# A change to a kernel

A Trainium2 kernel in raw Bass. Each change is traced through the code before it is run; then its result is given, and at the end why.

## The inputs

From the reference program:

~~~python
kernel_name = 'mk_gnn_resnorm_d2_gnn_r32_f093d8'
~~~

The reference program's inputs, by name, type and shape:

~~~text
x: float32 [50000, 128]
src: int32 [75000]
dst: int32 [75000]
L0_gnn_Wl0: float32 [128, 128]
L0_gnn_Wr0: float32 [128, 128]
L0_gnn_att0: float32 [128]
L0_gnn_b0: float32 [128]
L0_gnn_Wl1: float32 [128, 128]
L0_gnn_Wr1: float32 [128, 128]
L0_gnn_att1: float32 [128]
L0_gnn_b1: float32 [128]
L0_gnn_Wl2: float32 [128, 128]
L0_gnn_Wr2: float32 [128, 128]
L0_gnn_att2: float32 [128]
L0_gnn_b2: float32 [128]
L1_gnn_W1: float32 [128, 128]
L1_gnn_b1: float32 [128]
L1_gnn_WA: float32 [128, 128]
L1_gnn_WB: float32 [4, 128]
L1_gnn_W2: float32 [128, 256]
L1_gnn_b2: float32 [128]
~~~

## The kernel

This version passes the check below. Parts that the changes do not touch are left out, as marked.

~~~python
import concourse.bass as bass
from concourse import mybir
from contextlib import ExitStack
F32 = mybir.dt.float32
I32 = mybir.dt.int32
ALU = mybir.AluOpType
ACT = mybir.ActivationFunctionType
AX = mybir.AxisListType
P = 128
D = 128
N = 50000
E = 75000
MIX = 4
K = 8
COLS = -(-E // (P * 2 * K)) * 2 * K
CHUNKS = COLS // K
# ... lines 17 to 23 left out
TAIL = N - P * NJ
BIG = 1.0e30
SKIP = 65536.0
PAIRS = COLS // 2
KP = K // 2
# ... lines 29 to 32 left out
SLOPE = 0.2
class Chain:
    def __init__(self, eng, sem):
        self.eng, self.sem, self.n = eng, sem, 0
    def link(self, ins):
        self.n += 1
        ins.then_inc(self.sem, 1)
        self.eng.wait_ge(self.sem, self.n)
    def mark(self, ins):
        self.n += 1
        ins.then_inc(self.sem, 1)
        return self.n
    def after(self, n):
        if n is not None:
            self.eng.wait_ge(self.sem, n)
    def settle(self):
        self.eng.wait_ge(self.sem, self.n)
    def restart(self):
        self.eng.sem_inc(self.sem, 1)
# ... lines 52 to 54 left out
def run_bodies(eng, count, body):
    body(0, first=True, last=False)
    with eng.Fori(1, count - 1, 1) as i:
        body(i, first=False, last=False)
    body(count - 1, first=False, last=True)
def build(nc, t, out):
    ctx = ExitStack()
    with ctx:
        def sb(name, shape, dt=F32):
            return ctx.enter_context(nc.sbuf_tensor(name, shape, dt))
        def sem(name):
            return ctx.enter_context(nc.semaphore(name))
# ... lines 67 to 80 left out
        wat = sb("wat", [P, D])
        wbt = sb("wbt", [P, MIX])
        w2t = sb("w2t", [P, 2, D])
        b1_col = sb("b1_col", [P, 1])
        edge_dst = sb("edge_dst", [P, COLS + 2])
# ... lines 86 to 93 stand in the diff
        head = sb("head", [P, COLS])
        count = sb("count", [P, COLS + 1])
        inv_count = sb("inv_count", [P, COLS])
        first_node = sb("first_node", [P, 1], I32)
        own_row = sb("own_row", [P, 1], I32)
        fix_idx = sb("fix_idx", [P, 1], I32)
# ... lines 100 to 104 left out
        with ExitStack() as scope:
            edge_in = scope.enter_context(nc.sbuf_tensor("edge_in", [P, COLS + 2], I32))
            src_in = scope.enter_context(nc.sbuf_tensor("src_in", [P, COLS], I32))
# ... lines 108 to 112 left out
            both, only, dst_diff, pair_dst = (scope.enter_context(nc.sbuf_tensor(name, [P, PAIRS], F32))
                                              for name in ("both", "only", "dst_diff", "pair_dst"))
# ... lines 115 to 129 left out
            with nc.Block() as block:
# ... lines 131 to 152 left out
                def _(act):
                    with nc.allow_non_contiguous_dma(reason="biases, a word for each partition"):
                        for l in range(3):
                            act.dma_start(wlr[:, l, 0:D], t[f"L0_gnn_Wl{l}"]).then_inc(weights_in, 16)
                            act.dma_start(wlr[:, l, D:2 * D], t[f"L0_gnn_Wr{l}"]).then_inc(weights_in, 16)
                            act.dma_start(att[:, l, :], t[f"L0_gnn_att{l}"].unsqueeze(0).broadcast_to([P, D])).then_inc(weights_in, 16)
                            act.dma_start(gat_bias[:, l:l + 1], t[f"L0_gnn_b{l}"].unsqueeze(1)).then_inc(weights_in, 16)
                        act.dma_start(b1_col[:, :], t["L1_gnn_b1"].unsqueeze(1)).then_inc(weights_in, 16)
                    act.dma_start(b2_rows[:, :], t["L0_gnn_b2"].unsqueeze(0).broadcast_to([P, D])).then_inc(weights_in, 16)
                    act.dma_start(ob_rows[:, :], t["L1_gnn_b2"].unsqueeze(0).broadcast_to([P, D])).then_inc(weights_in, 16)
# ... lines 163 to 186 left out
                @block.vector
                def _(dve):
                    chain = Chain(dve, setup_chain)
                    dve.memset(edge_in[:, :], N).then_inc(padded, 1)
                    dve.memset(src_in[:, :], 0).then_inc(padded, 1)
# ... lines 192 to 203 stand in the diff
                    chain.link(dve.tensor_tensor(wide[:, :], here, after, ALU.is_equal))
                    chain.link(dve.scalar_tensor_tensor(scatter_idx[:, :], wide[:, :], SKIP, here, ALU.mult, ALU.add))
                    chain.link(dve.tensor_copy(first_dst[:, :], edge_dst[:, 1:2]))
                    chain.link(dve.tensor_scalar(wide[:, :], wide[:, :], -1.0, 1.0, ALU.mult, ALU.add))
                    chain.link(dve.scalar_tensor_tensor(head[:, :], here, first_dst[:, 0:1], wide[:, :], ALU.is_equal, ALU.mult))
                    chain.link(dve.tensor_reduce(small[:, 0:1], head[:, :], AX.X, ALU.add))
                    chain.link(dve.tensor_scalar(small[:, 1:2], small[:, 0:1], -SKIP, SKIP, ALU.mult, ALU.add))
                    chain.mark(dve.tensor_tensor(fix_idx[:, :], first_dst[:, :], small[:, 1:2], ALU.add))
                    chain.mark(dve.tensor_scalar(first_node[:, :], first_dst[:, :], float(N - 1), None, ALU.min))
                    def pairs(ap):
# ... lines 214 to 224 stand in the diff
                    dve.wait_ge(consts_made, 4)
                    chain.link(dve.tensor_reduce(small[:, 2:3], tri[:, :], AX.X, ALU.add))
                    chain.link(dve.tensor_scalar(small[:, 3:4], small[:, 2:3], 2.0, float(DUMP), ALU.mult, ALU.add))
# ... lines 228 to 233 stand in the diff
                    chain.link(dve.tensor_tensor(only[:, :], head_a, head_b, ALU.add))
                    chain.link(dve.tensor_scalar(both[:, :], both[:, :], -1.0, 1.0, ALU.mult, ALU.add))
                    chain.link(dve.tensor_tensor(only[:, :], only[:, :], both[:, :], ALU.mult))
                    chain.link(dve.tensor_scalar(dst_diff[:, :], pair_dst[:, :], -1.0, small[:, 4:5], ALU.mult, ALU.add))
                    chain.link(dve.tensor_tensor(dst_diff[:, :], dst_diff[:, :], only[:, :], ALU.mult))
                    chain.mark(dve.tensor_tensor(pair_idx[:, :], pair_dst[:, :], dst_diff[:, :], ALU.add))
                    chain.link(dve.tensor_reduce(small[:, 5:6], only[:, :], AX.X, ALU.add))
# ... lines 241 to 245 left out
                    chain.link(dve.tensor_tensor_scan(count[:, 1:COLS + 1], cont[:, :], wide[:, :], 0.0, ALU.mult, ALU.add))
# ... lines 247 to 259 left out
                    chain.settle()
        tables = [t["x"]] + gat_table
        signals = GatSignals(lambda name: sem(f"gat_{name}"))
        for l in range(3):
            with ExitStack() as scope:
                gat_layer(nc, scope, signals, l, tables[l], tables[l + 1], wlr[:, l, :], att[:, l, :],
                          gat_bias[:, l - 1:l] if l else None,
                          dict(ident=ident, ones=ones, gather_idx=gather_idx, inherit=inherit, pen=pen, mult=mult, head=head, first_node=first_node,
                               own_row=own_row, pair_idx=pair_idx, pick=pick,
# ... lines 269 to 272 left out
        with ExitStack() as scope:
            mixing_pass(nc, scope, hidden, agg_table,
                        dict(ident=ident, gather_idx=gather_idx, scatter_idx=scatter_idx, cont=cont,
# ... lines 276 to 280 left out
def gather(pool, dst, table, idx):
    return pool.indirect_dma_start(dst, None, table[:, :], bass.IndirectOffsetOnAxis(ap=idx, axis=0))
def scatter(pool, table, idx, rows):
    return pool.indirect_dma_start(table[:, :], bass.IndirectOffsetOnAxis(ap=idx, axis=0), rows, None,
                                   bounds_check=N - 1, oob_is_err=False)
def scatter_block(pool, table, idx, rows):
    return pool.indirect_dma_start(table[:, :], bass.IndirectOffsetOnAxis(ap=idx, axis=0), rows, None)
class GatSignals:
    def __init__(self, sem):
        self.seed_gathered = sem("seed_gathered")
        self.seed_turned = sem("seed_turned")
        self.seed_evacuated = sem("seed_evacuated")
        self.seed_projected = sem("seed_projected")
        self.idx_staged = sem("idx_staged")
        self.gathered = [sem(f"gathered{s}") for s in range(2)]
        self.turned = sem("turned")
# ... lines 297 to 303 stand in the diff
        self.part_ready = sem("part_ready")
        self.outs_ready = sem("outs_ready")
        self.scattered = sem("scattered")
        self.chain = sem("chain")
        self.pool_passed = sem("pool_passed")
        self.dve_passed = sem("dve_passed")
# ... lines 310 to 312 left out
        self.fix_pe = sem("fix_pe")
        self.fix_act = sem("fix_act")
def gat_layer(nc, scope, sg, l, table_in, table_out, w, att_rows, bias, c):
    def sb(name, shape, dt=F32):
        return scope.enter_context(nc.sbuf_tensor(f"g{l}_{name}", shape, dt))
    def ps(name):
        return scope.enter_context(nc.psum_tensor(f"g{l}_{name}", [P, 512], F32))
# ... lines 320 to 326 stand in the diff
    grown = sb("grown", [P, 2 * K])
    inv_sum = sb("inv_sum", [P, K])
    old_share = [sb(f"old_share{s}", [P, K]) for s in range(2)]
# ... lines 330 to 341 stand in the diff
    diag = sb("diag", [P, 2 * P])
    share = sb("share", [P, P + 1])
    share_t = sb("share_t", [P, P])
    fixed = sb("fixed", [P, D])
    st = sb("st", [P, 8])
# ... lines 347 to 350 left out
    BODIES = CHUNKS // 2
    DONE, TURNS = l * CHUNKS, l * BODIES
    STAGED = l * (CHUNKS // 4 * 4 + 4)
    with nc.Block() as block:
        @block.gpsimd
        def _(pool):
            gather(pool, rows[1][:, 0, :], table_in, c["first_node"][:, 0:1]).then_inc(sg.seed_gathered, 16)
            pool.wait_ge(sg.idx_staged, STAGED + 1)
            scatter(pool, table_out, c["fix_idx"][:, 0:1], fixed[:, :]).then_inc(sg.fix_scattered, 16)
            def step(v):
                if v.live(0):
                    n, s, r = v.chunk(0), v.slot(0, 2), v.slot(0, 4)
                    if not isinstance(n, int) or n >= 2:
                        pool.wait_ge(sg.turned, (n + (DONE - 1)) * 2)
                    elif n == 1:
                        pool.wait_ge(sg.seed_turned, l + 1)
                    pool.wait_ge(sg.idx_staged, n + (STAGED + 1))
                    pool.sem_inc(sg.pool_passed, 1)
                if v.live(4):
                    pool.wait_ge(sg.outs_ready, v.chunk(4) + (DONE + 1))
                    pool.sem_inc(sg.pool_passed, 1)
                    if isinstance(v.chunk(4), int) and v.chunk(4) == 0:
                        pool.wait_ge(sg.fix_scattered, 16 * (2 * l + 1))
                for j in range(KP):
                    if v.live(4):
                        n, s = v.chunk(4), v.slot(4, 2)
                        if not (isinstance(n, int) and n == 0 and j == 0):
                            pool.wait_ge(sg.scattered, n * (16 * KP) + (DONE * KP + j) * 16)
                            pool.sem_inc(sg.pool_passed, 1)
                        scatter_block(pool, table_out, sidx[s][:, j:j + 1],
                                      blocks[s][:, j, :, :].rearrange("p a d -> p (a d)")).then_inc(sg.scattered, 16)
                    if v.live(0):
                        s, r = v.slot(0, 2), v.slot(0, 4)
                        for k in (2 * j, 2 * j + 1):
                            gather(pool, rows[s][:, k, :], table_in, gidx[r][:, k:k + 1]).then_inc(sg.gathered[s], 16)
            pipeline(pool, CHUNKS, 4, 4, 4, step)
            pool.wait_ge(sg.scattered, 16 * KP * (DONE + CHUNKS))
        @block.tensor
        def _(pe):
            pe.wait_ge(sg.seed_gathered, 16 * (l + 1))
            pe.transpose(ps_b[0][:, 0:P], rows[1][:, 0, :], c["ident"][:, :]).then_inc(sg.seed_turned, 1)
            pe.wait_ge(sg.seed_evacuated, l + 1)
            pe.matmul(ps_b[0][:, P:2 * P], rows_t[0][:, 0:P], w[:, D:2 * D], start=True, stop=True).then_inc(sg.seed_projected, 1)
            def body(i, first, last):
                for s in range(2):
                    n = i * 2 + s
                    at = n + DONE
                    pe.wait_ge(sg.gathered[s], (i + (TURNS + 1)) * (16 * K))
                    for h in range(2):
                        if not (first and s == 0):
                            pe.wait_ge(sg.evacuated, at * 2 - 1 + h)
                        for k in range(4):
                            ins = pe.transpose(ps_t[h][:, k * P:(k + 1) * P], rows[s][:, 4 * h + k, :], c["ident"][:, :])
                        ins.then_inc(sg.turned, 1)
                    for j in range(4):
                        if j % 2 == 0:
                            pe.wait_ge(sg.evacuated, at * 2 + 1 + j // 2)
                        if not (first and s == 0):
                            pe.wait_ge(sg.xlr_ready, at * 4 - 3 + j)
                        for k in range(2):
                            kk = (2 * j + k) % 4
                            ins = pe.matmul(ps_x[j][:, k * 2 * D:(k + 1) * 2 * D],
                                            rows_t[j // 2][:, kk * P:(kk + 1) * P], w, start=True, stop=True)
                        ins.then_inc(sg.projected, 1)
            run_bodies(pe, BODIES, body)
        @block.scalar
        def _(act):
            act.wait_ge(sg.seed_turned, l + 1)
            activate(act, rows_t[0][:, 0:P], ps_b[0][:, 0:P]).then_inc(sg.seed_evacuated, 1)
            def evacuate(n, s, full):
                for h in range(2):
                    act.wait_ge(sg.turned, (n + DONE) * 2 + 1 + h)
                    if full:
                        act.wait_ge(sg.projected, (n + DONE) * 4 - 2 + 2 * h)
                    elif h == 0:
                        act.wait_ge(sg.seed_projected, l + 1)
                    activate(act, rows_t[h][:, :], ps_t[h][:, :]).then_inc(sg.evacuated, 1)
                for j in range(4):
                    act.wait_ge(sg.projected, (n + DONE) * 4 + 1 + j)
                    act.activation(xlr[s][:, 2 * j:2 * j + 2, :], ps_x[j][:, :].rearrange("p (a b) -> p a b", a=2),
                                   ACT.Copy).then_inc(sg.xlr_ready, 1)
            evacuate(0, 0, False)
            def body(i, first, last):
                for s in range(2):
# ... lines 435 to 442 stand in the diff
                    act.activation(grown[:, :], drop[:, :], ACT.Exp).then_inc(sg.grown_ready, 1)
                    for k in range(K):
                        act.wait_ge(sg.share_ready, at + 1)
                        act.activation(part[:, k, :], xlr[s][:, k, 0:D], ACT.Copy,
                                       scale=new_share[:, k:k + 1]).then_inc(sg.part_ready, 1)
            run_bodies(act, BODIES, body)
        @block.vector
        def _(dve):
# ... lines 451 to 507 stand in the diff
                new_chunk, old_chunk = v.live(0), v.live(1)
# ... lines 509 to 602 stand in the diff
                done.clear()
            pipeline(dve, CHUNKS, 4, 1, 4, step, settle)
            dve.wait_ge(sg.outs_ready, DONE + CHUNKS)
    with nc.Block() as block:
# ... lines 607 to 614 left out
        def _(dve):
# ... lines 616 to 619 left out
            chain.settle()
# ... lines 621 to 625 left out
            dve.wait_ge(sg.fix_pe, 3 * l + 1)
            chain.link(dve.tensor_tensor(share[:, 0:P], ps_b[1][:, 0:P], c["take_pen"][:, :], ALU.add))
# ... lines 628 to 630 left out
            chain.settle()
            dve.tensor_scalar(share[:, 0:P], share[:, 0:P], top, None, ALU.subtract).then_inc(sg.fix_dve, 1)
            dve.wait_ge(sg.fix_act, l + 1)
            chain.mark(dve.tensor_tensor(share[:, 0:P], share[:, 0:P], ps_b[1][:, P:2 * P], ALU.mult))
# ... lines 635 to 641 left out
            dve.wait_ge(sg.fix_pe, 3 * l + 2)
            dve.tensor_copy(share_t[:, :], ps_b[0][:, 0:P]).then_inc(sg.fix_dve, 1)
            dve.wait_ge(sg.fix_pe, 3 * l + 3)
            dve.wait_ge(sg.fix_gathered, 16 * (l + 1))
            dve.scalar_tensor_tensor(fixed[:, :], fixed[:, :], own_share, ps_b[1][:, 2 * P:3 * P],
# ... lines 647 to 652 left out
        @block.tensor
        def _(pe):
            pe.wait_ge(sg.fix_dve, 5 * l + 1)
            pe.matmul(ps_b[1][:, 0:2 * P], c["ones"][:, :], diag[:, :], start=True, stop=True).then_inc(sg.fix_pe, 1)
# ... lines 657 to 663 stand in the diff
    def chunk(self, lag):
        return self.i * self.unroll + (self.u - lag)
    def slot(self, lag, ring):
        return (self.u - lag) % ring
    def turn(self, lag, ring):
        return self.i * (self.unroll // ring) + (self.u - lag) // ring
    def live(self, lag):
        n = self.chunk(lag)
        return not isinstance(n, int) or 0 <= n < self.total
def pipeline(eng, total, unroll, lags, ring, step, after=None):
    first = -(-(lags + ring) // unroll)
    last = total // unroll
    def group(i, steps):
        for u in range(steps):
            step(Step(i, u, unroll, total))
        if after:
            after()
    for i in range(first):
        group(i, unroll)
    with eng.Fori(first, last, 1) as i:
        group(i, unroll)
    for v in range(last * unroll, total + lags, unroll):
        group(v // unroll, min(unroll, total + lags - v))
def wait(eng, sem, value):
    if not isinstance(value, int) or value > 0:
        eng.wait_ge(sem, value)
def is_tail(n):
    return isinstance(n, int) and n == NCHUNKS
def node_cols(n):
    return 1 if is_tail(n) else KN
def node_rows(table, n, store=False):
    if is_tail(n):
        lo = N - TAIL if store else N - P
        return table[lo:N, :].rearrange("(p j) d -> p j d", j=1)
    return table[0:P * NJ, :].rearrange("(p j) d -> p j d", p=P)[:, bass.ds(n * KN, KN), :]
def store_lo(n):
    return P - TAIL if is_tail(n) else 0
class RowNorm:
# ... lines 702 to 719 left out
    def squares(self, act, v, lag=0):
# ... lines 721 to 723 left out
        for j in range(k):
            ins = act.activation(self.sq[:, r, j, :], self.rows[r][:, j, :], ACT.Square,
                                 bias=self.neg_mean[r][:, j:j + 1], accum_out=self.sq_sum[r][:, j:j + 1])
        ins.then_inc(self.sq_ready, 1)
# ... lines 728 to 737 left out
    def normalise(self, dve, chain, v):
        n, r, k = v.chunk(2), v.slot(2, self.ring), node_cols(v.chunk(2))
        dve.wait_ge(self.rstd_ready, n + 1)
        for j in range(k):
            ins = dve.tensor_scalar(self.rows[r][:, j, :], self.rows[r][:, j, :], self.neg_mean[r][:, j:j + 1],
                                    self.rstd[r][:, j:j + 1], ALU.add, ALU.mult)
            if j < k - 1:
                chain.mark(ins)
        chain.settle()
        ins.then_inc(self.y_ready, 1)
def node_pass_hidden(nc, scope, x, gat_out, normed, hidden, c):
    def sb(name, shape, dt=F32):
        return scope.enter_context(nc.sbuf_tensor(f"nh_{name}", shape, dt))
    def ps(name):
        return scope.enter_context(nc.psum_tensor(f"nh_{name}", [P, 512], F32))
    def sem(name):
        return scope.enter_context(nc.semaphore(f"nh_{name}"))
    R = 8
# ... lines 756 to 763 left out
    ps_y, ps_h, ps_b = ([ps(f"{name}{s}") for s in range(2)] for name in ("ps_y", "ps_h", "ps_b"))
# ... lines 765 to 776 left out
    chain_sem = sem("chain")
    with nc.Block() as block:
# ... lines 779 to 800 left out
        def _(pool):
            pool.memset(norm.half[:, :], -0.5).then_inc(biased, 1)
            pool.wait_ge(biased, 1)
            def step(v):
                if v.live(0):
                    n, r, k = v.chunk(0), v.slot(0, L), node_cols(v.chunk(0))
                    pool.wait_ge(loaded[r], (v.turn(0, L) + 1) * 32)
                    pool.tensor_tensor(g_in[r][:, 0:k, :], g_in[r][:, 0:k, :],
                                       c["b2_rows"][:, :].unsqueeze(1).broadcast_to([P, k, D]),
# ... lines 810 to 814 left out
        def _(dve):
            chain = Chain(dve, chain_sem)
            def step(v):
                if v.live(0):
                    n, r, q, k = v.chunk(0), v.slot(0, R), v.slot(0, L), node_cols(v.chunk(0))
                    dve.wait_ge(biased, n + 2)
                    wait(dve, stored_y[r], v.turn(0, R) * 16)
# ... lines 822 to 831 left out
        def _(pe):
            def step(v):
                if v.live(3):
# ... lines 835 to 837 left out
                    for j in range(k):
                        ins = pe.transpose(ps_y[s][:, j * P:(j + 1) * P], y[r][:, j, :], c["ident"][:, :])
                    ins.then_inc(turned, 1)
# ... lines 841 to 845 left out
                if v.live(5):
# ... lines 847 to 849 left out
                    for j in range(k):
                        ins = pe.transpose(ps_b[s][:, j * P:(j + 1) * P], h_t[s][:, j * P:(j + 1) * P], c["ident"][:, :])
                    ins.then_inc(back, 1)
            pipeline(pe, total, L, 5, L, step)
        @block.scalar
        def _(act):
            def step(v):
# ... lines 857 to 868 left out
                if v.live(5):
                    n, r, s, k = v.chunk(5), v.slot(5, R), v.slot(5, 2), node_cols(v.chunk(5))
                    act.wait_ge(back, n + 1)
                    wait(act, stored_h[r], v.turn(5, R) * 16)
                    act.activation(h[r][:, 0:k, :], ps_b[s][:, 0:k * P].rearrange("p (a b) -> p a b", a=k),
                                   ACT.Copy).then_inc(h_ready, 1)
            pipeline(act, total, L, 5, L, step)
def mixing_pass(nc, scope, hidden, agg_table, c):
    def sb(name, shape, dt=F32):
        return scope.enter_context(nc.sbuf_tensor(f"mx_{name}", shape, dt))
    def ps(name):
        return scope.enter_context(nc.psum_tensor(f"mx_{name}", [P, 512], F32))
    def sem(name):
        return scope.enter_context(nc.semaphore(f"mx_{name}"))
    R = 4
    K = KM
# ... lines 885 to 887 left out
    gidx = [sb(f"gidx{r}", [P, K], I32) for r in range(R)]
    sidx = [sb(f"sidx{r}", [P, K], I32) for r in range(R)]
# ... lines 890 to 907 left out
    ps_b = ps("ps_b")
    idx_staged = sem("idx_staged")
    gathered = [sem(f"gathered{r}") for r in range(R)]
# ... lines 911 to 921 left out
    mixed = sem("mixed")
    outs_ready = sem("outs_ready")
    scattered = [sem(f"scattered{r}") for r in range(R)]
    chain_sem = sem("chain")
    pool_passed = sem("pool_passed")
    fix_pe, fix_act, fix_dve, fix_scattered = sem("fix_pe"), sem("fix_act"), sem("fix_dve"), sem("fix_scattered")
    def heads(ap):
        return ap.rearrange("p (m d) -> p m d", m=MIX)
    with nc.Block() as block:
        @block.gpsimd
        def _(pool):
            def step(v):
                if v.live(0):
                    n, r = v.chunk(0), v.slot(0, R)
                    wait(pool, prod_ready, (n - (R - 1)) * K)
                    pool.wait_ge(idx_staged, n + 1)
                    pool.sem_inc(pool_passed, 1)
                    for k in range(K):
                        gather(pool, rows[r][:, k, :], hidden, gidx[r][:, k:k + 1]).then_inc(gathered[r], 16)
                if v.live(LATE):
                    n, r = v.chunk(LATE), v.slot(LATE, R)
                    pool.wait_ge(outs_ready, n + 1)
                    pool.sem_inc(pool_passed, 1)
                    for k in range(K):
                        scatter(pool, agg_table, sidx[r][:, k:k + 1], outs[r][:, k, :]).then_inc(scattered[r], 16)
            pipeline(pool, MCHUNKS, R, LATE, R, step)
            for r in range(R):
                pool.wait_ge(scattered[r], 16 * K * MCHUNKS // R)
        @block.tensor
        def _(pe):
            def step(v):
                if v.live(0):
                    n, r, s = v.chunk(0), v.slot(0, R), v.slot(0, 2)
                    pe.wait_ge(gathered[r], (v.turn(0, R) + 1) * (16 * K))
                    wait(pe, rows_t_ready, n - 1)
                    for k in range(K):
                        ins = pe.transpose(ps_t[s][:, k * P:(k + 1) * P], rows[r][:, k, :], c["ident"][:, :])
                    ins.then_inc(turned, 1)
# ... lines 960 to 964 left out
                if v.live(2):
# ... lines 966 to 968 left out
                    for k in range(K):
                        ins = pe.matmul(ps_m[s][:, k * MIX:(k + 1) * MIX], up_t[s][:, k * P:(k + 1) * P],
                                        c["wbt"][:, :], start=True, stop=True)
                    ins.then_inc(mix_done, 1)
                if v.live(3):
# ... lines 974 to 976 left out
                    for k in range(K):
                        ins = pe.matmul(ps_own[:, :], head_diag[s][:, k, :], agg[s][:, k, :],
                                        start=isinstance(n, int) and n == 0 and k == 0, stop=False)
                    ins.then_inc(own_added, 1)
            pipeline(pe, MCHUNKS, R, 3, R, step)
        @block.scalar
        def _(act):
            def step(v):
# ... lines 985 to 994 left out
                if v.live(2):
                    n, s, r = v.chunk(2), v.slot(2, 2), v.slot(2, R)
                    act.wait_ge(mix_done, n + 1)
                    wait(act, mixed, n - 1)
# ... lines 999 to 1007 left out
                if v.live(2):
                    n, s, r = v.chunk(2), v.slot(2, 2), v.slot(2, R)
                    act.wait_ge(mix_ready, n + 1)
                    for k in range(K):
                        wait(act, agg_ready, (n - 2) * K + (k + 1))
                        for m in range(MIX):
                            ins = act.activation(prod[s][:, k, m * D:(m + 1) * D], rows[r][:, k, :], ACT.Copy,
                                                 scale=mix[s][:, k, m:m + 1])
                        ins.then_inc(prod_ready, 1)
            pipeline(act, MCHUNKS, R, 3, R, step)
        @block.vector
        def _(dve):
# ... lines 1020 to 1022 left out
            for n in range(R):
                dve.tensor_copy(gidx[n][:, :], c["gather_idx"][:, n * K:(n + 1) * K]).then_inc(idx_staged, 1)
            chain.settle()
            chain.restart()
            def prepare(v):
                n, s, r = v.chunk(2), v.slot(2, 2), v.slot(2, R)
                c0 = n * K
                now, new = bass.ds(c0, K), bass.ds(c0 + 1, K)
                dve.wait_ge(gathered[r], (v.turn(2, R) + 1) * (16 * K))
                dve.tensor_scalar(gidx[r][:, :], c["gather_idx"][:, bass.ds(c0 + R * K, K)], 0.0, None,
                                  ALU.add).then_inc(idx_staged, 1)
                wait(dve, own_added, n - 1)
                dve.tensor_tensor(head_diag[s][:, :, :], c["ident"][:, :].unsqueeze(1).broadcast_to([P, K, P]),
                                  c["head"][:, now].unsqueeze(2).broadcast_to([P, K, P]), ALU.mult).then_inc(diag_ready, 1)
                dve.wait_ge(mix_ready, n + 1)
                for m in range(MIX):
                    ins = dve.tensor_tensor_scan(mix_sum[:, m, new], c["cont"][:, now], mix[s][:, :, m],
                                                 mix_sum[:, m, bass.ds(c0, 1)], ALU.mult, ALU.add)
                    if m < MIX - 1:
                        chain.mark(ins)
                chain.settle()
                ins.then_inc(mixed, 1)
                dve.wait_ge(mixed, n + 1)
                chain.mark(dve.tensor_tensor(mix_mean[s][:, :, :], mix_sum[:, :, new].rearrange("p m k -> p k m"),
                                             c["inv_count"][:, now].unsqueeze(2).broadcast_to([P, K, MIX]), ALU.mult))
                wait(dve, gelu_ready, (n - 1) * K)
            def accumulate(v, k):
                n, s = v.chunk(2), v.slot(2, 2)
                prev = agg[1 - s][:, K - 1, :] if k == 0 else agg[s][:, k - 1, :]
                dve.wait_ge(prod_ready, n * K + (k + 1))
                if not (isinstance(n, int) and n == 0 and k == 0):
                    dve.wait_ge(agg_ready, n * K + k)
                dve.scalar_tensor_tensor(agg[s][:, k, :], prev, c["cont"][:, bass.ds(n * K + k, 1)], prod[s][:, k, :],
                                         ALU.mult, ALU.add).then_inc(agg_ready, 1)
            def contract(v, m):
                n, s, r = v.chunk(3), v.slot(3, 2), v.slot(3, R)
                if m == 0:
                    wait(dve, scattered[r], v.turn(3, R) * (16 * K))
                    dve.wait_ge(gelu_ready, (n + 1) * K)
                    chain.mark(dve.tensor_scalar(sidx[r][:, :], c["scatter_idx"][:, bass.ds(n * K, K)], 0.0, None, ALU.add))
                chain.settle()
                for k in range(K):
                    if m == 0:
                        ins = dve.tensor_scalar(outs[r][:, k, :], act_agg[s][:, k, 0:D], mix_mean[s][:, k, 0:1],
                                                None, ALU.mult)
                    else:
                        ins = dve.scalar_tensor_tensor(outs[r][:, k, :], act_agg[s][:, k, m * D:(m + 1) * D],
                                                       mix_mean[s][:, k, m:m + 1], outs[r][:, k, :], ALU.mult, ALU.add)
                    if m == MIX - 1 and k == K - 1:
                        chain.settle()
                        ins.then_inc(outs_ready, 1)
                    else:
                        chain.mark(ins)
# ... lines 1076 to 1084 left out
    with nc.Block() as block:
# ... lines 1086 to 1091 left out
        def _(pe):
            pe.matmul(ps_own[:, :], c["take"][:, :], agg[1][:, K - 1, :], start=False, stop=True).then_inc(fix_pe, 1)
            pe.wait_ge(fix_dve, 1)
            pe.matmul(ps_b[:, 0:MIX + 1], c["take"][:, :], states[:, :], start=True, stop=True).then_inc(fix_pe, 1)
# ... lines 1096 to 1100 left out
        def _(dve):
# ... lines 1102 to 1104 left out
            dve.wait_ge(fix_pe, 1)
# ... lines 1106 to 1110 left out
            dve.wait_ge(fix_pe, 2)
            chain.link(dve.tensor_tensor(own_small[:, :], own_small[:, :], ps_b[:, 0:MIX + 1], ALU.add))
# ... lines 1113 to 1117 left out
            chain.link(dve.tensor_tensor(heads(total[:, :]), heads(total[:, :]),
                                         own_small[:, 0:MIX].unsqueeze(2).broadcast_to([P, MIX, D]), ALU.mult))
            dve.tensor_reduce(fixed[:, :], total[:, :].rearrange("p (m d) -> p d m", m=MIX), AX.X, ALU.add).then_inc(fix_dve, 1)
def node_pass_out(nc, scope, agg_table, hidden, normed, out, c):
    def sb(name, shape, dt=F32):
        return scope.enter_context(nc.sbuf_tensor(f"no_{name}", shape, dt))
    def ps(name):
        return scope.enter_context(nc.psum_tensor(f"no_{name}", [P, 512], F32))
    def sem(name):
        return scope.enter_context(nc.semaphore(f"no_{name}"))
    R = 4
# ... lines 1129 to 1144 left out
    chain_sem = sem("chain")
    with nc.Block() as block:
# ... lines 1147 to 1162 left out
        def _(pool):
            pool.memset(norm.half[:, :], -0.5).then_inc(biased, 1)
            pool.wait_ge(biased, 1)
            def step(v):
                if v.live(0):
                    n, r, k = v.chunk(0), v.slot(0, L), node_cols(v.chunk(0))
                    pool.wait_ge(loaded[r], (v.turn(0, L) + 1) * 48)
# ... lines 1170 to 1176 left out
        def _(pe):
            def step(v):
                if v.live(0):
                    n, r, s, k = v.chunk(0), v.slot(0, L), v.slot(0, 2), node_cols(v.chunk(0))
                    pe.wait_ge(loaded[r], (v.turn(0, L) + 1) * 48)
                    for a in range(2):
                        wait(pe, feat_ready, n * 2 - 3 + a)
                        for j in range(k):
                            ins = pe.transpose(ps_f[a][s][:, j * P:(j + 1) * P], parts[a][r][:, j, :], c["ident"][:, :])
                        ins.then_inc(turned, 1)
                if v.live(1):
# ... lines 1188 to 1190 left out
                    for j in range(k):
                        for a in range(2):
                            ins = pe.matmul(ps_o[s][:, j * P:(j + 1) * P], feat_t[a][s][:, j * P:(j + 1) * P],
                                            c["w2t"][:, a, :], start=(a == 0), stop=(a == 1))
                    ins.then_inc(projected, 1)
# ... lines 1196 to 1209 left out
        def _(dve):
            chain = Chain(dve, chain_sem)
            def step(v):
                if v.live(0):
# ... lines 1214 to 1216 left out
                    wait(dve, stored[r], v.turn(0, R) * 16)
# ... lines 1218 to 1243 left out
~~~

## The check

Each version is built for the chip and then run in the instruction-level simulator with its race detector on. The run must end, and the outputs must be finite and agree with the reference within bounds. A version can fail by a data race, a semaphore race, a deadlock, NaN or inf, wrong values, a read of memory that it has not written, or a refusal by the build. The simulator fills memory that was never written with NaN and refuses most reads of bytes that still belong to an earlier tile.

## Change 1, to the kernel above

~~~diff
--- before.py
+++ after.py
@@ -86,8 +86,8 @@
         gather_idx = sb("gather_idx", [P, COLS + 2 * K], I32)
         scatter_idx = sb("scatter_idx", [P, COLS], I32)
         pair_idx = sb("pair_idx", [P, PAIRS], I32)
-        pick = sb("pick", [P, 3, PAIRS], I32)
-        inherit = sb("inherit", [P, COLS], I32)
+        pick = sb("pick", [P, 3, PAIRS + 2 * KP], I32)
+        inherit = sb("inherit", [P, COLS + 2 * K], I32)
         cont = sb("cont", [P, COLS])
         pen = sb("pen", [P, COLS])
         mult = sb("mult", [P, COLS])
@@ -192,12 +192,14 @@
                     dve.memset(zeros[:, :], 0.0).then_inc(padded, 1)
                     dve.wait_ge(edges_in, 16 * 7)
                     chain.mark(dve.memset(gather_idx[:, COLS:COLS + 2 * K], 0))
+                    chain.mark(dve.memset(inherit[:, COLS:COLS + 2 * K], 0))
+                    chain.mark(dve.memset(pick[:, :, :], 0))
                     chain.mark(dve.memset(count[:, 0:1], 0.0))
                     chain.mark(dve.tensor_copy(gather_idx[:, 0:COLS], src_in[:, ::-1]))
                     chain.link(dve.tensor_copy(edge_dst[:, :], edge_in[:, ::-1]))
                     here, before, after = edge_dst[:, 1:COLS + 1], edge_dst[:, 0:COLS], edge_dst[:, 2:COLS + 2]
                     chain.link(dve.tensor_tensor(cont[:, :], here, before, ALU.is_equal))
-                    chain.mark(dve.tensor_copy(inherit[:, :], cont[:, :]))
+                    chain.mark(dve.tensor_copy(inherit[:, 0:COLS], cont[:, :]))
                     chain.link(dve.tensor_scalar(mult[:, :], cont[:, :], -1.0, 2.0, ALU.mult, ALU.add))
                     chain.link(dve.memset(cont[:, 0:1], 0.0))
                     chain.link(dve.tensor_scalar(pen[:, :], cont[:, :], 1.0, BIG, ALU.subtract, ALU.mult))
@@ -214,11 +216,10 @@
                         p2 = ap.rearrange("p (c t) -> p c t", t=2)
                         return p2[:, :, 0], p2[:, :, 1]
                     (end_a, end_b), (dst_a, dst_b), (head_a, head_b) = pairs(wide[:, :]), pairs(here), pairs(head[:, :])
-                    chain.mark(dve.tensor_copy(pick[:, 1, :], end_a))
-                    chain.mark(dve.tensor_copy(pick[:, 2, :], end_b))
                     chain.link(dve.tensor_tensor(both[:, :], end_a, end_b, ALU.mult))
-                    chain.mark(dve.tensor_scalar(pick[:, 0, :], both[:, :], -1.0, 1.0, ALU.mult, ALU.add))
+                    chain.mark(dve.tensor_scalar(pick[:, 0, KP:KP + PAIRS], both[:, :], -1.0, 1.0, ALU.mult, ALU.add))
                     chain.link(dve.tensor_tensor(only[:, :], end_a, both[:, :], ALU.subtract))
+                    chain.mark(dve.tensor_copy(pick[:, 1, KP:KP + PAIRS], only[:, :]))
                     chain.link(dve.tensor_tensor(dst_diff[:, :], dst_a, dst_b, ALU.subtract))
                     chain.link(dve.tensor_tensor(dst_diff[:, :], dst_diff[:, :], only[:, :], ALU.mult))
                     chain.link(dve.tensor_tensor(pair_dst[:, :], dst_b, dst_diff[:, :], ALU.add))
@@ -228,6 +229,7 @@
                     chain.link(dve.tensor_scalar(small[:, 4:5], small[:, 2:3], 2.0, float(ALONE), ALU.mult, ALU.add))
                     chain.link(dve.tensor_tensor(only[:, :], only[:, :], end_b, ALU.add))
                     chain.link(dve.tensor_scalar(only[:, :], only[:, :], -1.0, 1.0, ALU.mult, ALU.add))
+                    chain.mark(dve.tensor_copy(pick[:, 2, KP:KP + PAIRS], only[:, :]))
                     chain.link(dve.tensor_scalar(dst_diff[:, :], pair_dst[:, :], -1.0, small[:, 3:4], ALU.mult, ALU.add))
                     chain.link(dve.tensor_tensor(dst_diff[:, :], dst_diff[:, :], only[:, :], ALU.mult))
                     chain.link(dve.tensor_tensor(pair_dst[:, :], pair_dst[:, :], dst_diff[:, :], ALU.add))
@@ -297,7 +299,7 @@
         self.evacuated = sem("evacuated")
         self.projected = sem("projected")
         self.xlr_ready = sem("xlr_ready")
-        self.summed = sem("summed")
+        self.xr_taken = sem("xr_taken")
         self.drop_ready = sem("drop_ready")
         self.grown_ready = sem("grown_ready")
         self.share_ready = sem("share_ready")
@@ -320,7 +322,6 @@
     rows = [sb(f"rows{s}", [P, K, D]) for s in range(2)]
     rows_t = [sb(f"rows_t{h}", [P, 4 * P]) for h in range(2)]
     xlr = [sb(f"xlr{s}", [P, K, 2 * D]) for s in range(2)]
-    xr_kept = sb("xr_kept", [P, D])
     mixed = sb("mixed", [P, K, D])
     score = sb("score", [P, K])
     drop = sb("drop", [P, 2 * K])
@@ -330,12 +331,12 @@
     new_share = sb("new_share", [P, K])
     tmp = sb("tmp", [P, K])
     part = sb("part", [P, K, D])
-    second = sb("second", [P, KP, D])
+    carry = sb("carry", [P, D])
     blocks = [sb(f"blocks{s}", [P, KP, 2, D]) for s in range(2)]
     gidx = [sb(f"gidx{r}", [P, K], I32) for r in range(4)]
     sidx = [sb(f"sidx{s}", [P, KP], I32) for s in range(2)]
-    picked = sb("picked", [P, 3, KP], I32)
-    mask = sb("mask", [P, K], I32)
+    picked = sb("picked", [P, 3, 4 * KP], I32)
+    mask = sb("mask", [P, 4 * K], I32)
     ps_t = [ps(f"ps_t{h}") for h in range(2)]
     ps_x = [ps(f"ps_x{j}") for j in range(4)]
     ps_b = [ps(f"ps_b{j}") for j in range(2)]
@@ -435,8 +436,8 @@
                     n = i * 2 + s
                     at = n + DONE
                     if not (last and s == 1):
+                        act.wait_ge(sg.xr_taken, at + 1)
                         if not (first and s == 0):
-                            act.wait_ge(sg.summed, at)
                             act.wait_ge(sg.part_ready, at * K)
                         evacuate(n + 1, 1 - s, True)
                     act.wait_ge(sg.drop_ready, at + 1)
@@ -451,57 +452,68 @@
             chain = Chain(dve, sg.chain)
             chain.mark(dve.memset(c["run_max"][:, 0:1], -BIG))
             chain.mark(dve.memset(c["run_sum"][:, 0:1], 0.0))
-            chain.mark(dve.memset(second[:, KP - 1, :], 0.0))
+            chain.mark(dve.memset(carry[:, :], 0.0))
             chain.mark(dve.memset(blocks[1][:, KP - 1, 0, :], 0.0))
             chain.link(dve.memset(fixed[:, :], 0.0))
             for r in range(4):
                 dve.tensor_copy(gidx[r][:, :], c["gather_idx"][:, r * K:(r + 1) * K]).then_inc(sg.idx_staged, 1)
             dve.wait_ge(sg.seed_projected, l + 1)
-            chain.mark(dve.tensor_copy(xr_kept[:, :], ps_b[0][:, P:2 * P]))
+            chain.mark(dve.tensor_copy(xlr[1][:, K - 1, D:2 * D], ps_b[0][:, P:2 * P]))
             chain.settle()
             chain.restart()
             run_max, run_sum = c["run_max"], c["run_sum"]
             done = {}
             def inherit_xr(v, k):
                 s = v.slot(0, 2)
-                prev = xr_kept[:, :] if k == 0 else xlr[s][:, k - 1, D:2 * D]
-                chain.after(done.get("xr"))
-                done["xr"] = chain.mark(dve.copy_predicated(xlr[s][:, k, D:2 * D],
-                                                            mask[:, k:k + 1].broadcast_to([P, D]), prev))
+                prev = xlr[1 - s][:, K - 1, D:2 * D] if k == 0 else xlr[s][:, k - 1, D:2 * D]
+                if k == 1:
+                    dve.wait_ge(sg.xr_taken, v.chunk(0) + (DONE + 1))
+                    dve.sem_inc(sg.dve_passed, 1)
+                elif k > 1:
+                    chain.after(done["xr"])
+                m = v.u * K + k
+                ins = dve.copy_predicated(xlr[s][:, k, D:2 * D], mask[:, m:m + 1].broadcast_to([P, D]), prev)
+                if k == 0:
+                    ins.then_inc(sg.xr_taken, 1)
+                else:
+                    done["xr"] = chain.mark(ins)
             def state(v, k):
                 n, s, j = v.chunk(1), v.slot(1, 2), k // 2
-                if k % 2 == 0:
-                    prev, to = second[:, (j - 1) % KP, :], blocks[s][:, j, 1, :]
-                else:
-                    prev, to = blocks[s][:, j, 1, :], second[:, j, :]
+                def place(k):
+                    return carry[:, :] if k in (-1, K - 1) else blocks[s][:, k // 2, 1 - k % 2, :]
                 dve.wait_ge(sg.part_ready, n * K + (DONE * K + k + 1))
                 chain.after(done.get("state"))
-                done["state"] = chain.mark(dve.scalar_tensor_tensor(to, prev, old_share[s][:, k:k + 1], part[:, k, :],
-                                                                    ALU.mult, ALU.add))
-            def choose(v, j, part_of):
-                if not v.live(1):
-                    return
-                s = v.slot(1, 2)
-                low, high = blocks[s][:, j, 0, :], blocks[s][:, j, 1, :]
-                kept = blocks[1 - s][:, KP - 1, 0, :] if j == 0 else blocks[s][:, j - 1, 0, :]
-                def where(row):
-                    return picked[:, row, j:j + 1].broadcast_to([P, D])
-                if part_of == 0:
-                    chain.after(done.get("low"))
-                    done["copied"] = chain.mark(dve.tensor_copy(low, kept))
-                elif part_of == 1:
-                    chain.after(done["copied"])
-                    done["first"] = chain.mark(dve.copy_predicated(low, where(1), high))
-                elif part_of == 2:
-                    chain.after(done["first"])
-                    done["high"] = chain.mark(dve.copy_predicated(high, where(0), kept))
-                else:
-                    chain.after(done["first"])
-                    if j == KP - 1:
-                        chain.after(done["high"])
-                    ins = dve.copy_predicated(low, where(2), second[:, j, :])
-                    if j < KP - 1:
-                        done["low"] = chain.mark(ins)
+                done["state"] = chain.mark(dve.scalar_tensor_tensor(place(k), place(k - 1), old_share[s][:, k:k + 1],
+                                                                    part[:, k, :], ALU.mult, ALU.add))
+            def chosen(v, row, lo, hi):
+                at = v.u * KP
+                return picked[:, row, at + lo:at + hi].unsqueeze(2).broadcast_to([P, hi - lo, D])
+            def place_last(v):
+                if v.live(1):
+                    chain.after(done["state"])
+                    done["last"] = chain.mark(dve.tensor_copy(blocks[v.slot(1, 2)][:, KP - 1, 0, :], carry[:, :]))
+            def take_first(v):
+                if v.live(1):
+                    b = blocks[v.slot(1, 2)]
+                    chain.after(done["last"])
+                    done["first"] = chain.mark(dve.copy_predicated(b[:, :, 0, :], chosen(v, 1, 0, KP), b[:, :, 1, :]))
+            def take_kept(v, j):
+                if v.live(1):
+                    s = v.slot(1, 2)
+                    kept = blocks[1 - s][:, KP - 1, 0:1, :] if j == 0 else blocks[s][:, j - 1, 0:1, :]
+                    chain.after(done["first"] if j == 0 else done["kept"])
+                    done["kept"] = chain.mark(dve.copy_predicated(blocks[s][:, j, 0:1, :], chosen(v, 2, j, j + 1), kept))
+            def pair_up(v, lo, hi):
+                if v.live(1):
+                    s = v.slot(1, 2)
+                    kept = blocks[1 - s][:, KP - 1:KP, 0, :] if lo == 0 else blocks[s][:, lo - 1:hi - 1, 0, :]
+                    if lo == 0:
+                        chain.after(done["first"])
+                    else:
+                        chain.settle()
+                    ins = dve.copy_predicated(blocks[s][:, lo:hi, 1, :], chosen(v, 0, lo, hi), kept)
+                    if hi < KP:
+                        chain.mark(ins)
                     else:
                         ins.then_inc(sg.outs_ready, 1)
             def step(v):
@@ -509,94 +521,77 @@
                 n, s = v.chunk(0), v.slot(0, 2)
                 at = n + DONE
                 now, new = bass.ds(n * K, K), bass.ds(n * K + 1, K)
-                if new_chunk:
-                    dve.wait_ge(sg.gathered[s], (v.turn(0, 2) + (TURNS + 1)) * (16 * K))
-                    if not isinstance(n, int) or n < CHUNKS // 4 * 4:
-                        dve.tensor_scalar(gidx[v.slot(0, 4)][:, :], c["gather_idx"][:, bass.ds((n + 4) * K, K)], 0.0, None,
-                                          ALU.add).then_inc(sg.idx_staged, 1)
-                    chain.after(done.get("xr"))
-                    done["mask"] = chain.mark(dve.tensor_copy(mask[:, :], c["inherit"][:, now]))
                 if old_chunk:
                     m, q = v.chunk(1), v.slot(1, 2)
-                    if not isinstance(m, int) or m >= 2:
-                        dve.wait_ge(sg.scattered, (m + (DONE - 1)) * (16 * KP))
                     if not isinstance(m, int) or m >= 1:
                         dve.wait_ge(sg.outs_ready, m + DONE)
-                    chain.mark(dve.tensor_scalar(sidx[q][:, :], c["pair_idx"][:, bass.ds(m * KP, KP)], 0.0, None, ALU.add))
-                    done["picked"] = chain.mark(dve.tensor_copy(picked[:, :, :], c["pick"][:, :, bass.ds(m * KP, KP)]))
+                if v.u == 0:
+                    chain.mark(dve.tensor_scalar(mask[:, :], c["inherit"][:, bass.ds(n * K, 4 * K)], 0, None, ALU.add))
+                    chain.link(dve.tensor_scalar(picked[:, :, :], c["pick"][:, :, bass.ds(n * KP, 4 * KP)], 0, None, ALU.add))
                 if new_chunk:
                     dve.wait_ge(sg.xlr_ready, at * 4 + 4)
-                    chain.after(done["mask"])
                     dve.sem_inc(sg.dve_passed, 1)
                 for k in range(K):
                     if new_chunk:
                         inherit_xr(v, k)
                     if old_chunk:
+                        if k == 0 and (not isinstance(m, int) or m >= 2):
+                            dve.wait_ge(sg.scattered, (m + (DONE - 1)) * (16 * KP))
                         state(v, k)
                 if old_chunk:
-                    chain.after(done["state"])
+                    chain.mark(dve.tensor_scalar(sidx[q][:, :], c["pair_idx"][:, bass.ds(m * KP, KP)], 0.0, None, ALU.add))
+                place_last(v)
                 if new_chunk:
                     chain.after(done["xr"])
-                    done["kept"] = chain.mark(dve.tensor_copy(xr_kept[:, :], xlr[s][:, K - 1, D:2 * D]))
-                choose(v, 0, 0)
+                    summed = chain.mark(dve.tensor_tensor(mixed[:, :, :], xlr[s][:, :, 0:D], xlr[s][:, :, D:2 * D], ALU.add))
+                take_first(v)
                 if new_chunk:
-                    chain.after(done["kept"])
-                    dve.tensor_tensor(mixed[:, :, :], xlr[s][:, :, 0:D], xlr[s][:, :, D:2 * D], ALU.add).then_inc(sg.summed, 1)
-                choose(v, 0, 1)
-                if new_chunk:
-                    dve.wait_ge(sg.summed, at + 1)
-                    chain.mark(dve.scalar_tensor_tensor(mixed[:, :, :], mixed[:, :, :], SLOPE, mixed[:, :, :], ALU.mult, ALU.max))
-                    leaky = chain.n
-                choose(v, 0, 2)
+                    chain.after(summed)
+                    leaky = chain.mark(dve.scalar_tensor_tensor(mixed[:, :, :], mixed[:, :, :], SLOPE, mixed[:, :, :],
+                                                                ALU.mult, ALU.max))
+                take_kept(v, 0)
                 if new_chunk:
                     chain.after(leaky)
                     weighted = chain.mark(dve.tensor_tensor(mixed[:, :, :], mixed[:, :, :],
                                                             att_rows.unsqueeze(1).broadcast_to([P, K, D]), ALU.mult))
-                choose(v, 0, 3)
+                pair_up(v, 0, 1)
                 if new_chunk:
                     chain.after(weighted)
                     scored = chain.mark(dve.tensor_reduce(score[:, :], mixed[:, :, :], AX.X, ALU.add))
-                choose(v, 1, 0)
+                take_kept(v, 1)
                 if new_chunk:
                     if not isinstance(n, int) or n >= 1:
                         dve.wait_ge(sg.share_ready, at)
                     chain.after(scored)
                     top = chain.mark(dve.tensor_tensor_scan(run_max[:, new], c["pen"][:, now], score[:, :],
                                                             run_max[:, bass.ds(n * K, 1)], ALU.add, ALU.max))
-                choose(v, 1, 1)
+                take_kept(v, 2)
                 if new_chunk:
                     chain.after(top)
                     chain.mark(dve.tensor_tensor(drop[:, K:2 * K], score[:, :], run_max[:, new], ALU.subtract))
                     sunk = chain.mark(dve.tensor_tensor(tmp[:, :], run_max[:, now], c["pen"][:, now], ALU.add))
-                choose(v, 1, 2)
+                take_kept(v, 3)
                 if new_chunk:
                     chain.after(sunk)
                     dve.tensor_tensor(drop[:, 0:K], tmp[:, :], run_max[:, new], ALU.subtract).then_inc(sg.drop_ready, 1)
-                choose(v, 1, 3)
-                for part_of in range(3):
-                    choose(v, 2, part_of)
+                pair_up(v, 1, KP)
                 if new_chunk:
                     dve.wait_ge(sg.grown_ready, at + 1)
                     fresh = chain.mark(dve.tensor_tensor(grown[:, K:2 * K], grown[:, K:2 * K], c["mult"][:, now], ALU.mult))
-                choose(v, 2, 3)
-                if new_chunk:
+                    if not isinstance(n, int) or n < CHUNKS // 4 * 4:
+                        dve.wait_ge(sg.gathered[s], (v.turn(0, 2) + (TURNS + 1)) * (16 * K))
+                        dve.tensor_scalar(gidx[v.slot(0, 4)][:, :], c["gather_idx"][:, bass.ds((n + 4) * K, K)], 0.0, None,
+                                          ALU.add).then_inc(sg.idx_staged, 1)
                     chain.after(fresh)
                     total = chain.mark(dve.tensor_tensor_scan(run_sum[:, new], grown[:, 0:K], grown[:, K:2 * K],
                                                               run_sum[:, bass.ds(n * K, 1)], ALU.mult, ALU.add))
-                choose(v, 3, 0)
-                if new_chunk:
                     chain.after(total)
                     inverse = chain.mark(dve.reciprocal(inv_sum[:, :], run_sum[:, new]))
                     carried = chain.mark(dve.tensor_tensor(tmp[:, :], grown[:, 0:K], run_sum[:, now], ALU.mult))
-                choose(v, 3, 1)
-                if new_chunk:
+                    chain.after(inverse)
+                    dve.tensor_tensor(new_share[:, :], grown[:, K:2 * K], inv_sum[:, :], ALU.mult).then_inc(sg.share_ready, 1)
                     chain.after(carried)
                     chain.mark(dve.tensor_tensor(old_share[s][:, :], tmp[:, :], inv_sum[:, :], ALU.mult))
-                choose(v, 3, 2)
-                if new_chunk:
-                    chain.settle()
-                    dve.tensor_tensor(new_share[:, :], grown[:, K:2 * K], inv_sum[:, :], ALU.mult).then_inc(sg.share_ready, 1)
-                choose(v, 3, 3)
             def settle():
                 chain.settle()
                 chain.restart()
@@ -657,7 +652,7 @@
             pe.wait_ge(sg.fix_dve, 5 * l + 3)
             pe.transpose(ps_b[0][:, 0:P], share[:, 0:P], c["ident"][:, :]).then_inc(sg.fix_pe, 1)
             pe.wait_ge(sg.fix_dve, 5 * l + 4)
-            pe.matmul(ps_b[1][:, 2 * P:3 * P], share_t[:, :], second[:, KP - 1, :], start=True, stop=True).then_inc(sg.fix_pe, 1)
+            pe.matmul(ps_b[1][:, 2 * P:3 * P], share_t[:, :], carry[:, :], start=True, stop=True).then_inc(sg.fix_pe, 1)
 class Step:
     def __init__(self, i, u, unroll, total):
         self.i, self.u, self.unroll, self.total = i, u, unroll, total
~~~

### Trace

1. The hunks, in order.
- `pick` grows to `[P, 3, PAIRS + 2 * KP]`, `inherit` to `COLS + 2 * K`.
- Setup memsets the `inherit` tail and all of `pick`, and copies into `inherit[:, 0:COLS]`.
- `pick` rows are stored from column KP: row 0 "not both", row 1 "a only", row 2 "neither".
- Semaphore `summed` becomes `xr_taken`.
- `xr_kept` and `second` go, `carry` arrives; `picked` and `mask` become four chunks wide.
- ACT waits on `xr_taken` instead of `summed`.
- DVE: new `inherit_xr`, `state`, `place_last`, `take_first`, `take_kept`, `pair_up`; the step is reordered. `scattered`, `gathered` and `sidx` move later, and `new_share` is issued before `old_share`.
- The fix matmul reads `carry`.

2. Sizes. COLS = 37 * 16 = 592, CHUNKS = 74, PAIRS = 296, KP = 4. The DVE pipeline has `first` = ceil(5/4) = 2 and `last` = 18, then group 18 with 3 steps (n = 72, 73, 74). Does group 18 read out of bounds? `inherit` is read at 576:608 with size 608, and `pick` at 288:304 with size 304. Both fit, and the memsets wrote the tails.

3. Is `picked` aligned with the old chunk? Chunk m = n - 1 reads columns u*4 + j, which hold `pick[(4i+u)*4 + j]`. With the shift by KP that is pair (n-1)*4 + j. For n = 74, u = 2: `pick` 296:300, pairs 292 to 295. Correct. For `mask`, column u*8 + k is `inherit[n*8+k]`. Correct.

4. Setup ordering. The `pick` and `inherit` memsets are marks; the later `chain.link(dve.tensor_copy(edge_dst...` waits for them before the new copies. `pick[:, 1, ...]` reads `only` after its link; the next write of `only` comes after further links. `pick[:, 2, ...]` likewise reads a linked `only`.

5. Is the pair choice the same? Formerly low = kept, then high where end_a, then the second state where end_b. Now low starts as the odd state, takes high where a only, and kept where neither. High takes kept where not both. The results match. States: k = 0 goes to `blocks[s][0,1]` from `carry`, k = 1 to `blocks[s][0,0]`, and k = 7 to `carry`, copied by `place_last` into `blocks[s][3,0]`. `take_first` waits on `done["last"]`, so slot [3,0] is filled before it is conditionally overwritten. `pair_up(v, 1, KP)` settles first, after `take_kept` 3, so `blocks[s][0:3, 0]` are final.

6. Does overwriting `mask` and `picked` at u = 0 meet old readers? The group-end `chain.settle()` covers the chained readers. The k = 0 predicated copy was covered by the k = 1 wait on `xr_taken`, and the last `pair_up` by `wait_ge(sg.outs_ready, m + DONE)`. Covered.

7. Can ACT overwrite `xlr[1 - s]` too early? For body n it waits `xr_taken >= at + 1`, so the k = 0 copy reading `xlr[1-s][:, 7, D:]` is complete. It also waits `part_ready >= at * K`; those parts needed `share_ready` of chunk n-1, which follows the waited-on `summed` mark that read `xlr[1-s]`. At n = 0 the seed in `xlr[1][:, 7, D:]` is read by DVE k = 0, whose increment makes `xr_taken` 1. Evacuation of chunk 1 waits for that. No cycle: the k = 0 copy needs only `xlr_ready >= 4`, given by `evacuate(0, 0, False)`.

8. Moved waits. `scattered` at k = 0 precedes the first write into `blocks[s]`, and `sidx[q]` is written later still. `outs_ready` is incremented after the settle in the last `pair_up`, so `sidx` is complete. The `gidx` rewrite keeps its `gathered` wait. Gather 4 ahead needs `idx_staged` n+5, while the current step needs only gathers already staged.

9. End of a step. The removed block was: `old_share` mark, then `chain.settle()`, then `new_share` with `share_ready`. That settle was one wait ordering the `old_share` write. Now `new_share` increments `share_ready`, then `chain.after(carried)`, then `chain.mark(... old_share[s] ...)` with no wait after it. What covers its reader?

10. The reader is `state(v, 0)` of the next step, reading `old_share[s][:, 0:1]` with s = `v.slot(1, 2)`, the same buffer. Case u = 0: the group-end settle covers it. Case n = 1, u = 1, m = 0, by hand:
- `outs_ready` wait: skipped, since m >= 1 is false.
- No mask or picked link, since u is 1.
- `xlr_ready >= 8`: ACT evacuated chunk 1 after `xr_taken >= 1`, set in step 0 before `old_share[0]` was issued.
- `inherit_xr(v, 0)`: no wait; its own increment is awaited only at k = 1.
- `scattered`: skipped for m = 0.
- `part_ready >= 1`: ACT's part 0 follows `share_ready >= 1`, which comes from `new_share`, issued before `old_share[0]`.
- `chain.after(done.get("state"))`: None, as step 0 had no old chunk.
So no wait reaches the increment of the `old_share[0]` write.

11. Does a middle trip fare better? For n = 10, u = 2, `done["state"]` is step 9's last state mark, a lower chain number than step 9's `old_share` mark. `outs_ready` and `scattered` concern earlier blocks. Still uncovered. Coverage returns only at `chain.after(done["xr"])` for k = 2, after states 0 and 1 have been issued; state 1 is covered by the k = 1 `xr_taken` wait or by `done["state"]`, so k = 0 is the exposed one.

12. Does the single Vector queue order it? The Trainium skill's VectorE page says the DRAIN does not make a same-engine read-after-write safe, with a `[P,1]` scalar operand measured stale when nothing intervenes. It also says one intervening DVE op removed the staleness, and a predicated copy does stand between here. That is an observation on silicon, not a semaphore order. The pair of accesses stays without an ordering wait, unlike its neighbours.

13. Remaining places. `grown`: `total` and `carried` are waited on before the next `drop_ready`, and so is `new_share`, through `share_ready`, so ACT's rewrite is safe. The fix matmul reads `carry` after the DVE block's end. Space changes by a few hundred bytes, with `second` and `xr_kept` removed. The 3-D masks have shape `[P, n, D]`, matching their outputs.

14. Values, bounds and progress hold. The fault met first is forecast as the unordered write of `old_share[0]` and its read by `state(v, 0)` in step 1 of layer 0, present on every schedule. A race detector that asks for a wait should report it as a data race.

Verdict before the run: it fails with a data race (chance of passing: 15 in 100).

### Result

The version failed with a data race.

~~~text
RaceCondition: Single-core race (core 0)
READ(g0_old_share0) without proper synchronization with prior op WRITE(g0_old_share0) which is DVE instruction #95, but this READ is only synchronized with DVE instructions through #94.
Prior Instruction I-1511 : DVE TensorTensor wait:S[gat_chain]>=20 out=[dt.float32@g0_old_share0_set:[[8, 128], [1, 8]]] in=[dt.float32@g0_tmp_set:[[8, 128], [1, 8]], dt.float32@g0_inv_sum_set:[[8, 128], [1, 8]]] op=AluOpType.mult  update:S[gat_chain]++1
Current Instruction I-1516 : DVE TensorScalarPtr wait:S[gat_part_ready]>=1 out=[dt.float32@g0_blocks0_set+128:[[1024, 128], [1, 128]]] in=[dt.float32@g0_carry_set:[[128, 128], [1, 128]], dt.float32@g0_old_share0_set:[[8, 128], [1, 1]], dt.float32@g0_part_set:[[1024, 128], [1, 128]]] op0=AluOpType.mult reverse0=False op1=AluOpType.add reverse1=False apply_transpose=False is_tensor_scalar_addr=False is_scalar_tensor_tensor=True is_tensor_tensor_scan=False negate_second_output=False  update:S[gat_chain]++1
~~~

## Trying a fix

Step 10 found this: DVE #95, I-1511, writes `old_share[0]` and adds to `gat_chain`. Its reader I-1516, `state(v, 0)` of chunk 0, waits only for `gat_part_ready >= 1`, which leaves #95 uncovered. The repair here makes that read wait on the write's own chain number.

~~~diff
--- before.py
+++ after.py
@@ -483,5 +483,5 @@
                     return carry[:, :] if k in (-1, K - 1) else blocks[s][:, k // 2, 1 - k % 2, :]
                 dve.wait_ge(sg.part_ready, n * K + (DONE * K + k + 1))
-                chain.after(done.get("state"))
+                chain.after(done.get("old_share" if k == 0 else "state"))
                 done["state"] = chain.mark(dve.scalar_tensor_tensor(place(k), place(k - 1), old_share[s][:, k:k + 1],
                                                                     part[:, k, :], ALU.mult, ALU.add))
@@ -592,5 +592,5 @@
                     dve.tensor_tensor(new_share[:, :], grown[:, K:2 * K], inv_sum[:, :], ALU.mult).then_inc(sg.share_ready, 1)
                     chain.after(carried)
-                    chain.mark(dve.tensor_tensor(old_share[s][:, :], tmp[:, :], inv_sum[:, :], ALU.mult))
+                    done["old_share"] = chain.mark(dve.tensor_tensor(old_share[s][:, :], tmp[:, :], inv_sum[:, :], ALU.mult))
             def settle():
                 chain.settle()
~~~

The first state of a step now waits for the previous step's `old_share` mark. That number is above its last state mark, so `carry` stays covered too. At u = 0 the entry is cleared and the group-end settle stands in. The awaited instruction was issued earlier, so no cycle arises, and no count or buffer changes. The remaining risk is a second fault in the reordered step that the first race hid; none was found in the printed lines. Chance of passing: 85 in 100.

The patched version passed the check.

The run confirms that the `old_share` mark awaited at k = 0 closes the race, and that no second fault shows in the simulator; the patched version was not run on a chip. The patch cures the fault. It adds only the order that the read needs and keeps the whole change, `new_share` before `old_share` included. It gives up only that state 0 could issue before the write had completed. The printed code shows no other place to mend.

## Why change 1 failed

The rule: a read needs a wait that the completion of the write reaches, or, on the same engine, an explicit drain between the two. The wait may count the write itself or a later instruction of the same chain, or it may be on another semaphore whose increment is ordered after the write. A wait whose increments descend only from instructions issued before the write does not order it. The message shows this: the read was synchronized only through #94, and the write was #95. The Trainium skill's VectorE page says that AWS's compiler treats a same-engine read after write as needing a semaphore. Before the change, the settle ahead of `new_share` put the `old_share` write before `share_ready`, and so before the `part_ready` that the state awaits.

The trace in hindsight. The forecast was right, by the right cause. Steps 9 and 10 decided it, and both hold.

Step 11 is false in "Coverage returns only at `chain.after(done["xr"])` for k = 2": state 1 already waits for state 0's chain number, which is higher than that of the `old_share` write, as the step's own next clause allows.

Step 13 is false in "Space changes by a few hundred bytes". Per partition, `second` and `xr_kept` free 2560 bytes. `carry`, `picked`, `mask`, `pick` and `inherit` add 512 + 144 + 96 + 96 + 64 = 912, so the total falls by 1648.

Step 12 is too wide in "a predicated copy does stand between here" if it is read for every exposed step. In step n = 74, where u is 2, no new chunk is live. `inherit_xr` is then not called, and `state(v, 0)` is the next Vector instruction after step 73's `old_share` write, with no Vector operation between them.

The patched version settles the doubts over bounds, `pick` alignment and moved waits in the simulator only.

To carry over. When a reordering moves a write behind the instruction whose semaphore its reader indirectly waits on, trace every wait before the first read in the next step, especially the early trips where conditional waits are skipped, and require one that counts the moved write, or whose increment is ordered after it, or, on the same engine, an explicit drain between the two.
